# Order of the VectorE work in the last slot of each batch, and the number of pipeline slots, in a raw-semaphore RWKV + MoE post-LN kernel

A Trainium2 kernel in raw Bass, reviewed for correctness before it was run.

## The reference

~~~python
import numpy as np
import jax
import jax.numpy as jnp
def _softmax(x, axis=-1):
    return jax.nn.softmax(x, axis=axis)
def _gelu(x):
    return jax.nn.gelu(x, approximate=True)
def _silu(x):
    return jax.nn.silu(x)
def _sigmoid(x):
    return jax.nn.sigmoid(x)
def _layernorm(x, axis=-1, eps=1e-05):
    m = jnp.mean(x, axis=axis, keepdims=True)
    v = jnp.var(x, axis=axis, keepdims=True)
    return (x - m) / jnp.sqrt(v + eps)
def _scatter_add(tgt, idx, src, axis=0):
    return tgt.at[idx].add(src)
def _segment_sum(src, seg, n):
    return jax.ops.segment_sum(src, seg, n)
kernel_name = 'mk_seq_postln_d1_jaxref_r4_98ecc4'
def setup_inputs(seed: int=0):
    np.random.seed(seed)
    _w = jnp.asarray
    def _L0_attn_setup():
        import jax, jax.numpy as jnp
        import numpy as np
        B, T, H = (4, 512, 512)
        def _wkv(time_decay, time_first, k, v):
            td = -jnp.exp(time_decay.astype(jnp.float32))
            tf = time_first.astype(jnp.float32)
            kT = jnp.swapaxes(k, 0, 1).astype(jnp.float32)
            vT = jnp.swapaxes(v, 0, 1).astype(jnp.float32)
            bd = (k.shape[0], k.shape[2])
            init = (jnp.zeros(bd, jnp.float32), jnp.zeros(bd, jnp.float32), jnp.full(bd, -1e+38, jnp.float32))
            def step(carry, kv_t):
                num, den, mx = carry
                kt, vt = kv_t
                mfo = jnp.maximum(mx, kt + tf)
                e1 = jnp.exp(mx - mfo)
                e2 = jnp.exp(kt + tf - mfo)
                out = (e1 * num + e2 * vt) / (e1 * den + e2)
                mfs = jnp.maximum(mx + td, kt)
                e1s = jnp.exp(mx + td - mfs)
                e2s = jnp.exp(kt - mfs)
                return ((e1s * num + e2s * vt, e1s * den + e2s, mfs), out)
            _, outT = jax.lax.scan(step, init, (kT, vT))
            return jnp.swapaxes(outT, 0, 1).astype(k.dtype)
        key = jax.random.key(seed)
        ks = jax.random.split(key, 10)
        s = 0.02
        return {'hidden': jax.random.normal(ks[0], (B, T, H), jnp.float32), 'time_decay': jax.random.normal(ks[1], (H,), jnp.float32), 'time_first': jax.random.normal(ks[2], (H,), jnp.float32), 'time_mix_key': jax.random.uniform(ks[3], (1, 1, H), jnp.float32), 'time_mix_value': jax.random.uniform(ks[4], (1, 1, H), jnp.float32), 'time_mix_receptance': jax.random.uniform(ks[5], (1, 1, H), jnp.float32), 'Wk': jax.random.normal(ks[6], (H, H), jnp.float32) * s, 'Wv': jax.random.normal(ks[7], (H, H), jnp.float32) * s, 'Wr': jax.random.normal(ks[8], (H, H), jnp.float32) * s, 'Wo': jax.random.normal(ks[9], (H, H), jnp.float32) * s}
    _L0_attn_in = _L0_attn_setup()
    def _L0_ffn_setup():
        import jax, jax.numpy as jnp
        import numpy as np
        H = 512
        E = 8
        K = 2
        I = 16
        key = jax.random.key(seed)
        k1, k2, k3, k4 = jax.random.split(key, 4)
        B, T = (2, 1024)
        x = jax.random.normal(k1, (B, T, H), dtype=jnp.float32)
        router_w = jax.random.normal(k2, (E, H), dtype=jnp.float32) / np.sqrt(H)
        down_w = jax.random.normal(k3, (E, I, H), dtype=jnp.float32) / np.sqrt(H)
        up_w = jax.random.normal(k4, (E, H, I), dtype=jnp.float32) / np.sqrt(I)
        return {'x': x, 'router_w': router_w, 'down_w': down_w, 'up_w': up_w}
    _L0_ffn_in = _L0_ffn_setup()
    _d = {'L0_attn_hidden': _L0_attn_in['hidden'], 'L0_attn_time_decay': _L0_attn_in['time_decay'], 'L0_attn_time_first': _L0_attn_in['time_first'], 'L0_attn_time_mix_key': _L0_attn_in['time_mix_key'], 'L0_attn_time_mix_value': _L0_attn_in['time_mix_value'], 'L0_attn_time_mix_receptance': _L0_attn_in['time_mix_receptance'], 'L0_attn_Wk': _L0_attn_in['Wk'], 'L0_attn_Wv': _L0_attn_in['Wv'], 'L0_attn_Wr': _L0_attn_in['Wr'], 'L0_attn_Wo': _L0_attn_in['Wo'], 'L0_ffn_router_w': _L0_ffn_in['router_w'], 'L0_ffn_down_w': _L0_ffn_in['down_w'], 'L0_ffn_up_w': _L0_ffn_in['up_w']}
    _x0 = _d['L0_attn_hidden']
    _d['L0_attn_hidden'] = jax.random.normal(jax.random.fold_in(jax.random.key(seed), 1), (8, 512, 512), dtype=_x0.dtype)
    del _x0
    return _d
def reference(L0_attn_hidden, L0_attn_time_decay, L0_attn_time_first, L0_attn_time_mix_key, L0_attn_time_mix_value, L0_attn_time_mix_receptance, L0_attn_Wk, L0_attn_Wv, L0_attn_Wr, L0_attn_Wo, L0_ffn_router_w, L0_ffn_down_w, L0_ffn_up_w):
    def _L0_attn_ref(hidden, time_decay, time_first, time_mix_key, time_mix_value, time_mix_receptance, Wk, Wv, Wr, Wo):
        import jax, jax.numpy as jnp
        import numpy as np
        B, T, H = (4, 512, 512)
        def _wkv(time_decay, time_first, k, v):
            td = -jnp.exp(time_decay.astype(jnp.float32))
            tf = time_first.astype(jnp.float32)
            kT = jnp.swapaxes(k, 0, 1).astype(jnp.float32)
            vT = jnp.swapaxes(v, 0, 1).astype(jnp.float32)
            bd = (k.shape[0], k.shape[2])
            init = (jnp.zeros(bd, jnp.float32), jnp.zeros(bd, jnp.float32), jnp.full(bd, -1e+38, jnp.float32))
            def step(carry, kv_t):
                num, den, mx = carry
                kt, vt = kv_t
                mfo = jnp.maximum(mx, kt + tf)
                e1 = jnp.exp(mx - mfo)
                e2 = jnp.exp(kt + tf - mfo)
                out = (e1 * num + e2 * vt) / (e1 * den + e2)
                mfs = jnp.maximum(mx + td, kt)
                e1s = jnp.exp(mx + td - mfs)
                e2s = jnp.exp(kt - mfs)
                return ((e1s * num + e2s * vt, e1s * den + e2s, mfs), out)
            _, outT = jax.lax.scan(step, init, (kT, vT))
            return jnp.swapaxes(outT, 0, 1).astype(k.dtype)
        shifted = jnp.pad(hidden, ((0, 0), (1, 0), (0, 0)))[:, :-1]
        key = hidden * time_mix_key + shifted * (1.0 - time_mix_key)
        value = hidden * time_mix_value + shifted * (1.0 - time_mix_value)
        rec = hidden * time_mix_receptance + shifted * (1.0 - time_mix_receptance)
        k = key @ Wk
        v = value @ Wv
        r = jax.nn.sigmoid(rec @ Wr)
        rwkv = _wkv(time_decay, time_first, k, v)
        return r * rwkv @ Wo
    def _L0_ffn_ref(x, router_w, down_w, up_w):
        import jax, jax.numpy as jnp
        import numpy as np
        H = 512
        E = 8
        K = 2
        I = 16
        logits = jnp.einsum('bth,eh->bte', x, router_w)
        weights = jax.nn.softmax(logits, axis=-1)
        top_w, top_idx = jax.lax.top_k(weights, K)
        topk_mask = jnp.sum(jax.nn.one_hot(top_idx, E, dtype=x.dtype), axis=-2)
        gate = weights * topk_mask
        h = jnp.einsum('bth,eih->beti', x, down_w)
        a = jax.nn.silu(h)
        expert_out = jnp.einsum('beti,ehi->beth', a, up_w)
        out = jnp.einsum('beth,bte->bth', expert_out, gate)
        return out
    x = L0_attn_hidden
    x = _layernorm(x + _L0_attn_ref(x, L0_attn_time_decay, L0_attn_time_first, L0_attn_time_mix_key, L0_attn_time_mix_value, L0_attn_time_mix_receptance, L0_attn_Wk, L0_attn_Wv, L0_attn_Wr, L0_attn_Wo), axis=-1)
    x = _layernorm(x + _L0_ffn_ref(x, L0_ffn_router_w, L0_ffn_down_w, L0_ffn_up_w), axis=-1)
    return x
_drawn_inputs = setup_inputs
def setup_inputs(seed=0):
    import zlib
    import numpy as np
    out = dict(_drawn_inputs(seed))
    spreads = {}
    factors = {'L0_attn_time_mix_key': 4.851,
     'L0_attn_time_mix_receptance': 5.471,
     'L0_attn_Wk': 3.529,
     'L0_attn_Wr': 3.493,
     'L0_attn_time_first': 3.13}
    for name, (base, spread) in spreads.items():
        noise = np.random.default_rng([zlib.crc32(name.encode()), seed]).standard_normal(out[name].shape)
        drawn = base * np.exp(spread * noise) if base else spread * noise
        out[name] = jnp.asarray(drawn.astype(out[name].dtype))
    for name, factor in factors.items():
        out[name] = (out[name] * factor).astype(out[name].dtype)
    return out
~~~

## The kernel before

This version deadlocked:

~~~text
DeadlockException: Deadlock detected!
simulate(): machine quiescent with 12 timeline(s) still parked — deadlock:
  core 0 I-1845: parked on SemWait { wait: SyncWait { sync_type: semaphore, id: 151, ant_name: Some("s_rw"), wait_mode: sem_ge_imm, wait_value: Some(2), wait_reg: None }, receive_overhead_ns: 8 }
  core 0 I-1847: parked on DeviceAcquire { device: Engine { engine: Activation, component: WAIT_STAGE }, role: OTHER, parts: DeviceParts { mask: 65535, mode: 0 } }
  core 0 I-1849: parked on DeviceAcquire { device: Engine { engine: Activation, component: WAIT_STAGE }, role: OTHER, parts: DeviceParts { mask: 65535, mode: 0 } }
  core 0 I-253: parked on SemWait { wait: SyncWait { sync_type: semaphore, id: 126, ant_name: Some("s_lo"), wait_mode: sem_ge_imm, wait_value: Some(16), wait_reg: None }, receive_overhead_ns: 12 }
  core 0 I-3084: parked on SemWait { wait: SyncWait { sync_type: semaphore, id: 126, ant_name: Some("s_lo"), wait_mode: sem_ge_imm, wait_value: Some(13), wait_reg: None }, receive_overhead_ns: 7 }
  core 0 I-3086: parked on DeviceAcquire { device: Engine { engine: DVE, component: WAIT_STAGE }, role: OTHER, parts: DeviceParts { mask: 65535, mode: 0 } }
  core 0 I-4846: parked on SemWait { wait: SyncWait { sync_type: semaphore, id: 125, ant_name: Some("s_hi"), wait_mode: sem_ge_imm, wait_value: Some(13), wait_reg: None }, receive_overhead_ns: 35 }
[cut]
~~~

~~~python
from contextlib import ExitStack
import concourse.bass as bass
from concourse import mybir
F32 = mybir.dt.float32
F32R = mybir.dt.float32r
ALU = mybir.AluOpType
ACT = mybir.ActivationFunctionType
AX = mybir.AxisListType
NB, T, H = 8, 512, 512
C = H // 128
NT = T // 128
E, I = 8, 16
EI = E * I
HD = EI + E
U = NB * C
NEG = -1e38
EPS = 1e-5
TABLES = "natural_log_exp_and_others"
def rwkv_moe_postln(nc, x, xt, vec, wk, wv, wr, wo, dr, up, tri, out):
    with ExitStack() as ctx:
        def sb(name, shape, dt=F32):
            return ctx.enter_context(nc.sbuf_tensor(name, shape, dt))
        def bank(name, n=1):
            return ctx.enter_context(nc.psum_tensor(name, [128, 512 * n], F32))
        def sem(name):
            return ctx.enter_context(nc.semaphore(name))
        WKH, WKL = sb("WKH", [128, C, H], F32R), sb("WKL", [128, C, H], F32R)
        WVH, WVL = sb("WVH", [128, C, H], F32R), sb("WVL", [128, C, H], F32R)
        WR, WO = sb("WR", [128, C, H]), sb("WO", [128, C, H])
        DR = sb("DR", [128, C, HD])
        UP = sb("UP", [128, H])
        IDN = sb("IDN", [128, 128])
        TRI = sb("TRI", [128, E * E])
        VEC = sb("VEC", [128, 5, C])
        CST = sb("CST", [128, 6, C])
        XT = [sb(f"XT{i}", [128, C, T + 1]) for i in range(2)]
        XN = [sb(f"XN{i}", [128, NT, H]) for i in range(2)]
        D = sb("D", [128, C, T])
        KT = [sb(f"KT{i}", [128, T]) for i in range(2)]
        KH, KL = sb("KH", [128, C, T], F32R), sb("KL", [128, C, T], F32R)
        VH, VL = sb("VH", [128, C, T], F32R), sb("VL", [128, C, T], F32R)
        REC = sb("REC", [128, C, T])
        M = sb("M", [128, T + 1])
        W = [sb(f"W{i}", [128, T]) for i in range(2)]
        EX = [sb(f"EX{i}", [128, 4, T]) for i in range(2)]
        NUM = [sb(f"NUM{i}", [128, T + 1]) for i in range(2)]
        DEN = [sb(f"DEN{i}", [128, T + 1]) for i in range(2)]
        TT = [sb(f"TT{i}", [128, T]) for i in range(2)]
        NN = [sb(f"NN{i}", [128, T]) for i in range(2)]
        RW = [sb(f"RW{i}", [128, C, T]) for i in range(2)]
        X1T = sb("X1T", [128, C, T])
        S1, S2 = X1T[:, 0, :], X1T[:, 1, :]
        GT, EQ = X1T[:, 2, 0:256], X1T[:, 2, 256:512]
        HS = sb("HS", [128, NT, HD])
        AGT = sb("AGT", [128, T])
        GS = sb("GS", [128, 3, NT * E])
        GM = sb("GM", [128, 3, NT])
        LN = [[sb(f"ST{i}", [128, NT, 6]), sb(f"MV{i}", [128, NT, 2]), sb(f"LV{i}", [128, NT]),
               sb(f"RS{i}", [128, NT]), sb(f"NM{i}", [128, NT])] for i in range(2)]
        PK, PR = bank("PK"), bank("PR")
        PV = [bank("PV0"), bank("PV1")]
        PY = bank("PY", 2)
        PX = [bank("PX0"), bank("PX1")]
        TD, TF, NTD, CC, NCC = (CST[:, i, :] for i in range(5))
        ONE, EPC = CST[:, 5, 0:1], CST[:, 5, 1:2]
        def sems(names):
            return {n: sem("s_" + n) for n in names.split()}
        q = sems("vec wst0 wst1 wr wo dr up tri out0 out1 xt0 xt1 xn0 xn1 "
                 "cst cm idn etd td cc hw lw z0 "
                 "d kt hi lo rec k v r m w rl ex1 ex2 den p dd num a bb c e ab n t g ln q f rw "
                 "wo_ res st ag lv rs nm nrm tr x1t h hc gx gm gd gr gs gw gt ge gq ga gk gg "
                 "sa se sl sn sq sg sh agd agt agc up_ res2 st2 ag2 lv2 rs2 nm2 nrm2")
        block = ctx.enter_context(nc.Block())
        SLOTS = range(U + 6)
        def unit(u):
            return 0 <= u < U
        def batch(b):
            return 0 <= b < NB
        @block.sync
        def _(eng):
            def load_xt(b):
                if b >= 2:
                    eng.wait_ge(q["rec"], C * (b - 1))
                eng.dma_start(XT[b % 2][:, :, 1:T + 1], xt[b].rearrange("(c p) t -> p c t", p=128))\
                   .then_inc(q[f"xt{b % 2}"], 16)
            def load_xn(b):
                if b >= 2:
                    eng.wait_ge(q[f"out{b % 2}"], 16 * (b // 2))
                eng.dma_start(XN[b % 2][:, :, :], x[b].rearrange("(n p) h -> p n h", p=128))\
                   .then_inc(q[f"xn{b % 2}"], 16)
            def store(b):
                eng.wait_ge(q["nrm2"], NT * (b + 1))
                eng.dma_start(out[b].rearrange("(n p) h -> p n h", p=128), XN[b % 2][:, :, :])\
                   .then_inc(q[f"out{b % 2}"], 16)
            def load_w(dst, src, s):
                eng.dma_start(dst[:, :, :], src.rearrange("(c p) n -> p c n", p=128)).then_inc(q[s], 16)
            eng.dma_start(VEC[:, :, :], vec).then_inc(q["vec"], 16)
            load_xt(0)
            load_w(RW[0], wk, "wst0")
            load_w(RW[1], wv, "wst1")
            load_w(WR, wr, "wr")
            load_xt(1)
            load_w(WO, wo, "wo")
            load_w(DR, dr, "dr")
            eng.dma_start(UP[:, :], up).then_inc(q["up"], 16)
            eng.dma_start(TRI[:, :], tri).then_inc(q["tri"], 16)
            load_xn(0)
            load_xn(1)
            for b in range(NB):
                if b + 2 < NB:
                    load_xt(b + 2)
                if b >= 2:
                    store(b - 2)
                    load_xn(b)
            store(NB - 2)
            store(NB - 1)
            for i in range(2):
                eng.wait_ge(q[f"out{i}"], 16 * (NB // 2))
        @block.tensor
        def _(eng):
            def split(dst, ah, al, bh, bl, j):
                o = slice(128 * j, 128 * j + 128)
                terms = [(ah, bh), (al, bh), (ah, bl)]
                for i, (w_, m_) in enumerate(terms):
                    for c in range(C):
                        last = eng.matmul(dst[:, :], w_[:, c, o], m_[:, c, :],
                                          start=(i == 0 and c == 0), stop=(i == 2 and c == C - 1))
                return last
            def kvr(u):
                b, j = divmod(u, C)
                if u == 0:
                    eng.wait_ge(q["hw"], 1)
                    eng.wait_ge(q["lw"], 1)
                if j == 0:
                    eng.wait_ge(q["lo"], 8 * b + C)
                eng.wait_ge(q["w"], u)
                split(PK, WKH, WKL, KH, KL, j).then_inc(q["k"], 1)
                if u == 0:
                    eng.wait_ge(q["hw"], 2)
                    eng.wait_ge(q["lw"], 2)
                if j == 0:
                    eng.wait_ge(q["lo"], 8 * b + 2 * C)
                if u >= 2:
                    eng.wait_ge(q["bb"], u - 1)
                split(PV[u % 2], WVH, WVL, VH, VL, j).then_inc(q["v"], 1)
                if u == 0:
                    eng.wait_ge(q["wr"], 16)
                if j == 0:
                    eng.wait_ge(q["rec"], C * (b + 1))
                eng.wait_ge(q["n"], u)
                for c in range(C):
                    last = eng.matmul(PR[:, :], WR[:, c, 128 * j:128 * j + 128], REC[:, c, :],
                                      start=(c == 0), stop=(c == C - 1))
                last.then_inc(q["r"], 1)
            def project(t):
                b, n = divmod(t, NT)
                if n == 0:
                    eng.wait_ge(q["rw"], C * (b + 1))
                    eng.wait_ge(q["hc"], b)
                    if b == 0:
                        eng.wait_ge(q["wo"], 16)
                if n >= 2:
                    eng.wait_ge(q["res"], t - 1)
                for c in range(C):
                    last = eng.matmul(PY[:, 512 * (t % 2):512 * (t % 2) + 512],
                                      RW[b % 2][:, c, 128 * n:128 * n + 128], WO[:, c, :],
                                      start=(c == 0), stop=(c == C - 1))
                last.then_inc(q["wo_"], 1)
            def turn(t):
                b, n = divmod(t, NT)
                if t == 0:
                    eng.wait_ge(q["idn"], 1)
                if n == 0:
                    eng.wait_ge(q["res2"], NT * b)
                if n >= 2:
                    eng.wait_ge(q["x1t"], t - 1)
                eng.wait_ge(q["nrm"], t + 1)
                for c in range(C):
                    last = eng.transpose(PX[t % 2][:, 128 * c:128 * c + 128],
                                         XN[b % 2][:, n, 128 * c:128 * c + 128], IDN[:, :])
                last.then_inc(q["tr"], 1)
            def hidden(t):
                b, n = divmod(t, NT)
                if t == 0:
                    eng.wait_ge(q["dr"], 16)
                if n == 0:
                    eng.wait_ge(q["res"], NT * (b + 1))
                eng.wait_ge(q["x1t"], t + 1)
                o = 512 * (n // 2) + HD * (n % 2)
                for c in range(C):
                    last = eng.matmul(PY[:, o:o + HD], X1T[:, c, 128 * n:128 * n + 128], DR[:, c, :],
                                      start=(c == 0), stop=(c == C - 1))
                last.then_inc(q["h"], 1)
            def ffn_up(b):
                eng.wait_ge(q["agd"], b + 1)
                for n in range(NT):
                    last = eng.transpose(PX[0][:, 128 * n:128 * n + 128], S2[:, 128 * n:128 * n + 128],
                                         IDN[:, :])
                last.then_inc(q["agt"], 1)
                eng.wait_ge(q["agc"], b + 1)
                if b == 0:
                    eng.wait_ge(q["up"], 16)
                for n in range(NT):
                    t = NT * b + n
                    if n >= 2:
                        eng.wait_ge(q["res2"], t - 1)
                    eng.matmul(PX[(n + 1) % 2][:, :], AGT[:, 128 * n:128 * n + 128], UP[:, :],
                               start=True, stop=True).then_inc(q["up_"], 1)
            for s in SLOTS:
                b, j = divmod(s, C)
                if unit(s):
                    kvr(s)
                if j == 0 and batch(b - 2):
                    ffn_up(b - 2)
                if j in (1, 2) and batch(b - 1):
                    for n in range(2):
                        project(NT * (b - 1) + 2 * (j - 1) + n)
                if j == 3 and batch(b - 1):
                    t = NT * (b - 1)
                    turn(t)
                    turn(t + 1)
                    turn(t + 2)
                    hidden(t)
                    turn(t + 3)
                    for n in range(1, NT):
                        hidden(t + n)
        @block.scalar
        def _(eng):
            eng.preload_act_table_set(TABLES)
            def act(s, *a, **k):
                eng.activation(*a, **k).then_inc(q[s], 1)
            def decay_gates(u):
                j, w, ex = u % C, W[u % 2], EX[u % 2]
                eng.wait_ge(q["w"], u + 1)
                if u >= 2:
                    eng.wait_ge(q["c"], u - 1)
                    eng.wait_ge(q["e"], u - 1)
                if u == 0:
                    eng.wait_ge(q["cc"], 2)
                act("rl", ex[:, 0, :], w[:, :], ACT.Relu, bias=NCC[:, j:j + 1])
                act("rl", ex[:, 1, :], w[:, :], ACT.Relu, bias=CC[:, j:j + 1], scale=-1.0)
                act("rl", ex[:, 2, :], w[:, :], ACT.Relu)
                act("rl", ex[:, 3, :], w[:, :], ACT.Relu, scale=-1.0)
            def decay_exps(u):
                ex = EX[u % 2]
                eng.wait_ge(q["rl"], 4 * u + 2)
                act("ex1", ex[:, 0:2, :], ex[:, 0:2, :], ACT.Exp, scale=-1.0)
                eng.wait_ge(q["rl"], 4 * u + 4)
                act("ex2", ex[:, 2:4, :], ex[:, 2:4, :], ACT.Exp, scale=-1.0)
            def receptance(u):
                eng.wait_ge(q["r"], u + 1)
                if u >= 2:
                    eng.wait_ge(q["q"], u - 1)
                act("ab", TT[u % 2][:, :], PR[:, :], ACT.Abs)
                if u >= 2:
                    eng.wait_ge(q["rw"], u - 1)
                act("n", NN[u % 2][:, :], PR[:, :], ACT.Relu, scale=-1.0)
                eng.wait_ge(q["ab"], u + 1)
                act("t", TT[u % 2][:, :], TT[u % 2][:, :], ACT.Exp, scale=-1.0)
            def log_g(u):
                eng.wait_ge(q["g"], u + 1)
                act("ln", TT[u % 2][:, :], TT[u % 2][:, :], ACT.Ln)
            def factor(u):
                eng.wait_ge(q["q"], u + 1)
                act("f", NN[u % 2][:, :], NN[u % 2][:, :], ACT.Exp, scale=-1.0)
            def highs(b, val):
                for c in range(C):
                    i = 8 * b + C * val + c
                    eng.wait_ge(q["kt"], i + 1)
                    if c == 0:
                        eng.wait_ge(q["v" if val else "k"], C * b)
                    act("hi", (VH if val else KH)[:, c, :], KT[i % 2][:, :], ACT.Copy)
            def rstd(b, k):
                x_ = "2" if k else ""
                _, mv, lv, rs, _ = LN[k]
                eng.wait_ge(q["ag" + x_], NT * (b + 1))
                act("lv" + x_, lv[:, :], mv[:, :, 1], ACT.Ln, bias=EPC)
                eng.wait_ge(q["lv" + x_], b + 1)
                act("rs" + x_, rs[:, :], lv[:, :], ACT.Exp, scale=-0.5)
            def normalise(b, k):
                x_ = "2" if k else ""
                _, _, _, rs, nm = LN[k]
                eng.wait_ge(q["nm" + x_], b + 1)
                for n in range(NT):
                    act("nrm" + x_, XN[b % 2][:, n, :], XN[b % 2][:, n, :], ACT.Identity,
                        bias=nm[:, n:n + 1], scale=rs[:, n:n + 1])
            def turned(t):
                b, n = divmod(t, NT)
                eng.wait_ge(q["tr"], t + 1)
                if n == 0:
                    eng.wait_ge(q["agt"], b)
                act("x1t", X1T[:, :, 128 * n:128 * n + 128],
                    PX[t % 2][:, :].rearrange("p (c t) -> p c t", c=C), ACT.Copy)
            def ffn_in(b):
                eng.wait_ge(q["h"], NT * (b + 1))
                eng.wait_ge(q["agd"], b)
                act("hc", HS[:, :, :].rearrange("p (a n) h -> p a (n h)", a=2),
                    PY[:, :].rearrange("p (a h) -> p a h", a=2)[:, :, 0:2 * HD], ACT.Copy)
                hid = HS[:, :, 0:EI]
                s1, s2 = (s.rearrange("p (n h) -> p n h", n=NT) for s in (S1, S2))
                eng.wait_ge(q["hc"], b + 1)
                act("sa", s1, hid, ACT.Abs)
                act("sn", s2, hid, ACT.Relu, scale=-1.0)
                eng.wait_ge(q["sa"], b + 1)
                act("se", S1, S1, ACT.Exp, scale=-1.0)
                eng.wait_ge(q["gd"], b + 1)
                act("gx", GS[:, 0, :], GS[:, 0, :], ACT.Exp)
                eng.wait_ge(q["se"], b + 1)
                act("sl", S1, S1, ACT.Ln, bias=ONE)
            def ffn_mid(b):
                eng.wait_ge(q["sq"], b + 1)
                act("sg", S1, S1, ACT.Exp, scale=-1.0)
            def ffn_out(b):
                eng.wait_ge(q["agt"], b + 1)
                eng.wait_ge(q["up_"], NT * b)
                act("agc", AGT[:, :], PX[0][:, :], ACT.Copy)
            eng.wait_ge(q["vec"], 16)
            act("etd", NTD, VEC[:, 0, :], ACT.Exp)
            eng.wait_ge(q["wst0"], 16)
            act("hw", WKH[:, :, :], RW[0][:, :, :], ACT.Copy)
            highs(0, 0)
            eng.wait_ge(q["wst1"], 16)
            act("hw", WVH[:, :, :], RW[1][:, :, :], ACT.Copy)
            highs(0, 1)
            for s in SLOTS:
                b, j = divmod(s, C)
                if unit(s - 2):
                    log_g(s - 2)
                if j == 0 and batch(b - 2):
                    ffn_in(b - 2)
                if j == 2 and batch(b - 2):
                    normalise(b - 2, 1)
                if unit(s):
                    decay_gates(s)
                if unit(s - 2):
                    factor(s - 2)
                if unit(s):
                    decay_exps(s)
                if j == 0 and batch(b - 2):
                    ffn_mid(b - 2)
                if j == 1 and batch(b - 2):
                    rstd(b - 2, 1)
                if j == 3 and batch(b - 1):
                    rstd(b - 1, 0)
                if j == 3 and batch(b + 1):
                    highs(b + 1, 0)
                if j == 3 and batch(b - 1):
                    normalise(b - 1, 0)
                if unit(s):
                    receptance(s)
                if j == 0 and batch(b - 2):
                    ffn_out(b - 2)
                if j == 3 and batch(b + 1):
                    highs(b + 1, 1)
                if j == 3 and batch(b - 1):
                    for n in range(NT):
                        turned(NT * (b - 1) + n)
        @block.vector
        def _(eng):
            def scan_max(u):
                j = u % C
                eng.wait_ge(q["k"], u + 1)
                eng.wait_ge(q["w"], u)
                eng.tensor_tensor_scan(M[:, 1:T + 1], TD[:, j:j + 1].to_broadcast([128, T]), PK[:, :], NEG,
                                       ALU.add, ALU.max).then_inc(q["m"], 1)
                eng.wait_ge(q["m"], u + 1)
                if u >= 2:
                    eng.wait_ge(q["rl"], 4 * (u - 1))
                eng.scalar_tensor_tensor(out=W[u % 2][:, :], in0=PK[:, :], scalar=VEC[:, 1, j:j + 1],
                                         in1=M[:, 0:T], op0=ALU.add, op1=ALU.subtract).then_inc(q["w"], 1)
            def sums(u):
                ex, num, den, pv = EX[u % 2], NUM[u % 2], DEN[u % 2], PV[u % 2]
                eng.wait_ge(q["ex1"], u + 1)
                eng.tensor_tensor_scan(den[:, 1:T + 1], ex[:, 0, :], ex[:, 1, :], 0.0, ALU.mult, ALU.add)\
                   .then_inc(q["den"], 1)
                eng.wait_ge(q["v"], u + 1)
                eng.wait_ge(q["den"], u + 1)
                eng.tensor_tensor(ex[:, 1, :], ex[:, 1, :], pv[:, :], ALU.mult).then_inc(q["p"], 1)
                eng.wait_ge(q["ex2"], u + 1)
                eng.tensor_tensor(den[:, 0:T], ex[:, 2, :], den[:, 0:T], ALU.mult).then_inc(q["dd"], 1)
                eng.wait_ge(q["p"], u + 1)
                eng.tensor_tensor_scan(num[:, 1:T + 1], ex[:, 0, :], ex[:, 1, :], 0.0, ALU.mult, ALU.add)\
                   .then_inc(q["num"], 1)
                eng.wait_ge(q["num"], u + 1)
                eng.tensor_tensor(num[:, 0:T], ex[:, 2, :], num[:, 0:T], ALU.mult).then_inc(q["a"], 1)
                eng.wait_ge(q["a"], u + 1)
                eng.tensor_tensor(ex[:, 2, :], ex[:, 3, :], pv[:, :], ALU.mult).then_inc(q["bb"], 1)
                eng.wait_ge(q["bb"], u + 1)
                eng.tensor_tensor(num[:, 0:T], num[:, 0:T], ex[:, 2, :], ALU.add).then_inc(q["c"], 1)
            def gate(u):
                eng.wait_ge(q["e"], u + 1)
                eng.wait_ge(q["t"], u + 1)
                eng.scalar_tensor_tensor(out=TT[u % 2][:, :], in0=TT[u % 2][:, :], scalar=1.0,
                                         in1=DEN[u % 2][:, 0:T], op0=ALU.add, op1=ALU.mult)\
                   .then_inc(q["g"], 1)
            def weigh(u):
                b, j = divmod(u, C)
                eng.wait_ge(q["f"], u + 1)
                eng.wait_ge(q["c"], u + 1)
                if j == 0 and b >= 2:
                    eng.wait_ge(q["wo_"], NT * (b - 1))
                if u == 0:
                    eng.wait_ge(q["lw"], 2)
                eng.tensor_tensor(RW[b % 2][:, j, :], NUM[u % 2][:, 0:T], NN[u % 2][:, :], ALU.mult)\
                   .then_inc(q["rw"], 1)
            def mixes(b, which):
                xs = XT[b % 2]
                for c in range(C):
                    i = 8 * b + C * which + c
                    eng.wait_ge(q["d"], C * b + c + 1)
                    if which < 2:
                        if i >= 2:
                            eng.wait_ge(q["lo"], i - 1)
                        dst, s = KT[i % 2][:, :], "kt"
                    else:
                        if c == 0:
                            eng.wait_ge(q["r"], C * b)
                        dst, s = REC[:, c, :], "rec"
                    eng.scalar_tensor_tensor(out=dst, in0=D[:, c, :], scalar=VEC[:, 2 + which, c:c + 1],
                                             in1=xs[:, c, 0:T], op0=ALU.mult, op1=ALU.add)\
                       .then_inc(q[s], 1)
            def residual(t, k):
                x_ = "2" if k else ""
                b, n = divmod(t, NT)
                st, mv, *_ = LN[k]
                xn = XN[b % 2][:, n, :]
                if k == 0:
                    if n == 0:
                        eng.wait_ge(q[f"xn{b % 2}"], 16 * (b // 2 + 1))
                    eng.wait_ge(q["wo_"], t + 1)
                    y = PY[:, 512 * (t % 2):512 * (t % 2) + 512]
                else:
                    eng.wait_ge(q["up_"], t + 1)
                    y = PX[(n + 1) % 2][:, :]
                eng.tensor_tensor(xn, xn, y, ALU.add).then_inc(q["res" + x_], 1)
            def stats(t, k):
                x_ = "2" if k else ""
                b, n = divmod(t, NT)
                st, mv, *_ = LN[k]
                xn = XN[b % 2][:, n, :]
                eng.wait_ge(q["res" + x_], t + 1)
                eng.bn_stats(st[:, n, :], xn).then_inc(q["st" + x_], 1)
            def moments(t, k):
                x_ = "2" if k else ""
                b, n = divmod(t, NT)
                st, mv, *_ = LN[k]
                eng.wait_ge(q["st" + x_], t + 1)
                if n == 0:
                    eng.wait_ge(q["lv" + x_], b)
                eng.bn_aggr(mv[:, n, :], st[:, n, :]).then_inc(q["ag" + x_], 1)
            def offsets(b, k):
                x_ = "2" if k else ""
                _, mv, _, rs, nm = LN[k]
                eng.wait_ge(q["rs" + x_], b + 1)
                eng.wait_ge(q["nrm" + x_], NT * b)
                eng.scalar_tensor_tensor(out=nm[:, :], in0=mv[:, :, 0], scalar=-1.0, in1=rs[:, :],
                                         op0=ALU.mult, op1=ALU.mult).then_inc(q["nm" + x_], 1)
            def row(k):
                return GS[:, k, :].rearrange("p (n e) -> p n e", n=NT)
            def over(a):
                return a.unsqueeze(2).to_broadcast([128, NT, E])
            def gate_max(b):
                lg = HS[:, :, EI:HD]
                eng.wait_ge(q["hc"], b + 1)
                eng.tensor_reduce(GM[:, 0, :], lg, AX.X, ALU.max).then_inc(q["gm"], 1)
                eng.wait_ge(q["gm"], b + 1)
                eng.tensor_tensor(row(0), lg, over(GM[:, 0, :]), ALU.subtract).then_inc(q["gd"], 1)
            def gate_top(b):
                def pick(a, k):
                    return row(1).unsqueeze(k).to_broadcast([128, NT, E, E])
                gt, eq = (g.rearrange("p (n e f) -> p n e f", n=NT, e=E) for g in (GT, EQ))
                tri = TRI[:, :].rearrange("p (e f) -> p e f", e=E).unsqueeze(1).to_broadcast([128, NT, E, E])
                eng.wait_ge(q["gx"], b + 1)
                eng.tensor_reduce(GM[:, 1, :], row(0), AX.X, ALU.add).then_inc(q["gs"], 1)
                eng.wait_ge(q["gs"], b + 1)
                eng.reciprocal(GM[:, 2, :], GM[:, 1, :]).then_inc(q["gr"], 1)
                eng.wait_ge(q["gr"], b + 1)
                eng.tensor_tensor(row(1), row(0), over(GM[:, 2, :]), ALU.mult).then_inc(q["gw"], 1)
                eng.wait_ge(q["gw"], b + 1)
                if b == 0:
                    eng.wait_ge(q["tri"], 16)
                eng.tensor_tensor(eq, pick(row(1), 2), pick(row(1), 3), ALU.is_equal).then_inc(q["ge"], 1)
                eng.tensor_tensor(gt, pick(row(1), 2), pick(row(1), 3), ALU.is_gt).then_inc(q["gt"], 1)
                eng.wait_ge(q["ge"], b + 1)
                eng.tensor_tensor(EQ, EQ, tri, ALU.mult).then_inc(q["gq"], 1)
                eng.wait_ge(q["gq"], b + 1)
                eng.wait_ge(q["gt"], b + 1)
                eng.tensor_tensor(GT, GT, EQ, ALU.add).then_inc(q["ga"], 1)
                eng.wait_ge(q["ga"], b + 1)
                eng.tensor_reduce(row(2), gt, AX.X, ALU.add).then_inc(q["gk"], 1)
                eng.wait_ge(q["gk"], b + 1)
                eng.scalar_tensor_tensor(out=GS[:, 2, :], in0=GS[:, 2, :], scalar=2.0, in1=GS[:, 1, :],
                                         op0=ALU.is_lt, op1=ALU.mult).then_inc(q["gg"], 1)
            def silu_log(b):
                eng.wait_ge(q["sl"], b + 1)
                eng.wait_ge(q["sn"], b + 1)
                eng.tensor_tensor(S1, S1, S2, ALU.add).then_inc(q["sq"], 1)
            def silu_gate(b):
                s1 = S1.rearrange("p (n h) -> p n h", n=NT)
                eng.wait_ge(q["sg"], b + 1)
                eng.tensor_tensor(s1, s1, HS[:, :, 0:EI], ALU.mult).then_inc(q["sh"], 1)
                eng.wait_ge(q["sh"], b + 1)
                eng.wait_ge(q["gg"], b + 1)
                a = S1.rearrange("p (n i) -> p n i", i=I)
                o = S2.rearrange("p (n i) -> p n i", i=I)
                eng.tensor_tensor(o, a, GS[:, 2, :].unsqueeze(2).to_broadcast([128, NT * E, I]), ALU.mult)\
                   .then_inc(q["agd"], 1)
            eng.memset(M[:, 0:1], NEG).then_inc(q["z0"], 1)
            for i in range(2):
                eng.memset(NUM[i][:, 0:1], 0.0).then_inc(q["z0"], 1)
                eng.memset(DEN[i][:, 0:1], 0.0).then_inc(q["z0"], 1)
            eng.memset(ONE, 1.0).then_inc(q["z0"], 1)
            eng.memset(EPC, EPS).then_inc(q["z0"], 1)
            eng.wait_ge(q["z0"], 7)
            eng.wait_ge(q["etd"], 1)
            eng.tensor_scalar(TD, NTD, -1.0, None, ALU.mult).then_inc(q["td"], 1)
            eng.wait_ge(q["td"], 1)
            eng.tensor_tensor(CC, TD, VEC[:, 1, :], ALU.add).then_inc(q["cc"], 1)
            eng.wait_ge(q["cc"], 1)
            eng.tensor_scalar(NCC, CC, -1.0, None, ALU.mult).then_inc(q["cc"], 1)
            mixes(0, 0)
            for i, (h, l) in enumerate(((WKH, WKL), (WVH, WVL))):
                eng.wait_ge(q["hw"], i + 1)
                eng.tensor_tensor(l[:, :, :], RW[i][:, :, :], h[:, :, :].bitcast(F32), ALU.subtract)\
                   .then_inc(q["lw"], 1)
                mixes(0, i + 1)
            for s in SLOTS:
                b, j = divmod(s, C)
                if j == 0 and batch(b - 2):
                    gate_max(b - 2)
                if j == 1 and batch(b - 2):
                    for n in range(NT):
                        residual(NT * (b - 2) + n, 1)
                        if n:
                            stats(NT * (b - 2) + n - 1, 1)
                    stats(NT * (b - 2) + NT - 1, 1)
                    for n in range(NT):
                        moments(NT * (b - 2) + n, 1)
                if j in (2, 3) and batch(b - 1):
                    t = NT * (b - 1) + 2 * (j - 2)
                    for f in (residual, stats, moments):
                        for n in range(2):
                            f(t + n, 0)
                if unit(s):
                    scan_max(s)
                if j == 3 and batch(b + 1):
                    mixes(b + 1, 0)
                if j == 3 and batch(b - 1):
                    offsets(b - 1, 0)
                if j == 1 and batch(b - 2):
                    offsets(b - 2, 1)
                if j == 0 and batch(b - 2):
                    gate_top(b - 2)
                    silu_log(b - 2)
                if unit(s - 1):
                    sums(s - 1)
                if j == 0 and batch(b - 2):
                    silu_gate(b - 2)
                if j == 3 and batch(b + 1):
                    mixes(b + 1, 1)
                if unit(s - 2):
                    weigh(s - 2)
                if unit(s - 1):
                    gate(s - 1)
                if j == 3 and batch(b + 1):
                    mixes(b + 1, 2)
        @block.gpsimd
        def _(eng):
            def difference(b, c):
                if b == 0 and c == 0:
                    eng.wait_ge(q["cm"], 2)
                if c == 0:
                    eng.wait_ge(q[f"xt{b % 2}"], 16 * (b // 2 + 1))
                    eng.wait_ge(q["rec"], C * b)
                eng.tensor_tensor(D[:, c, :], XT[b % 2][:, c, 1:T + 1], XT[b % 2][:, c, 0:T], ALU.subtract)\
                   .then_inc(q["d"], 1)
            def lows(b, val):
                hi, lo = (VH, VL) if val else (KH, KL)
                for c in range(C):
                    i = 8 * b + C * val + c
                    eng.wait_ge(q["hi"], i + 1)
                    eng.tensor_tensor(lo[:, c, :], KT[i % 2][:, :], hi[:, c, :].bitcast(F32), ALU.subtract)\
                       .then_inc(q["lo"], 1)
            def denominator(u):
                eng.wait_ge(q["dd"], u + 1)
                eng.wait_ge(q["ex2"], u + 1)
                eng.tensor_tensor(DEN[u % 2][:, 0:T], DEN[u % 2][:, 0:T], EX[u % 2][:, 3, :], ALU.add)\
                   .then_inc(q["e"], 1)
            def exponent(u):
                eng.wait_ge(q["ln"], u + 1)
                eng.wait_ge(q["n"], u + 1)
                eng.tensor_tensor(NN[u % 2][:, :], TT[u % 2][:, :], NN[u % 2][:, :], ALU.add)\
                   .then_inc(q["q"], 1)
            for i in range(2):
                eng.memset(XT[i][:, :, 0:1], 0.0).then_inc(q["cm"], 1)
            for c in range(C):
                difference(0, c)
            lows(0, 0)
            lows(0, 1)
            eng.memset(IDN[:, :], 0.0).then_inc(q["cm"], 1)
            eng.wait_ge(q["cm"], 3)
            eng.affine_select(out=IDN[:, :], in_=IDN[:, :], compare_op=ALU.not_equal, fill=1.0, base=0,
                              pattern=[[-1, 128]], channel_multiplier=1).then_inc(q["idn"], 1)
            for s in SLOTS:
                b, j = divmod(s, C)
                if unit(s - 2):
                    exponent(s - 2)
                if j < 3 and batch(b + 1):
                    for c in ((0, 1), (2,), (3,))[j]:
                        difference(b + 1, c)
                if j == 3 and batch(b + 1):
                    lows(b + 1, 0)
                if unit(s - 1):
                    denominator(s - 1)
                if j == 3 and batch(b + 1):
                    lows(b + 1, 1)
def kernel(L0_attn_hidden, L0_attn_time_decay, L0_attn_time_first, L0_attn_time_mix_key,
           L0_attn_time_mix_value, L0_attn_time_mix_receptance, L0_attn_Wk, L0_attn_Wv, L0_attn_Wr,
           L0_attn_Wo, L0_ffn_router_w, L0_ffn_down_w, L0_ffn_up_w):
    import numpy as np
    import concourse.bacc as bacc
    from concourse.bass_utils import run_bass_kernel_spmd
    x = np.ascontiguousarray(L0_attn_hidden)
    rows = [np.asarray(a).reshape(C, 128) for a in
            (L0_attn_time_decay, L0_attn_time_first, L0_attn_time_mix_key, L0_attn_time_mix_value,
             L0_attn_time_mix_receptance)]
    down = np.asarray(L0_ffn_down_w).reshape(EI, H)
    arrays = {
        "x": x,
        "xt": np.ascontiguousarray(x.transpose(0, 2, 1)),
        "vec": np.ascontiguousarray(np.stack(rows).transpose(2, 0, 1)),
        "wk": np.ascontiguousarray(L0_attn_Wk),
        "wv": np.ascontiguousarray(L0_attn_Wv),
        "wr": np.ascontiguousarray(L0_attn_Wr),
        "wo": np.ascontiguousarray(L0_attn_Wo),
        "dr": np.ascontiguousarray(np.concatenate([down, np.asarray(L0_ffn_router_w)]).T),
        "up": np.ascontiguousarray(np.asarray(L0_ffn_up_w).transpose(0, 2, 1).reshape(EI, H)),
        "tri": np.broadcast_to(np.tril(np.ones((E, E), np.float32), -1).reshape(1, E * E), (128, E * E)).copy(),
    }
    nc = bacc.Bacc("TRN2", target_bir_lowering=False, num_devices=1)
    args = [nc.dram_tensor("in_" + n, a.shape, mybir.dt.from_np(a.dtype), kind="ExternalInput").ap()
            for n, a in arrays.items()]
    out = nc.dram_tensor("out_0", (NB, T, H), F32, kind="ExternalOutput").ap()
    rwkv_moe_postln(nc, *args, out)
    r = run_bass_kernel_spmd(nc, [{"in_" + n: a for n, a in arrays.items()}], core_ids=[0])
    return r.results[0]["out_0"]
~~~

## The change

The kernel software-pipelines 32 (batch, channel-block) units over five engines with hand-placed semaphores. The projections, the two layer norms and the MoE of earlier batches are folded into the slots of later ones. In the slot that prepares the next batch, VectorE now finishes `weigh(s - 2)` and `gate(s - 1)` before it forms the value mix and the receptance mix. The slot range grows by one, so that the final normalisation of the last batch has a slot.

~~~diff
--- before.py
+++ after.py
@@ -70,9 +70,9 @@
                  "d kt hi lo rec k v r m w rl ex1 ex2 den p dd num a bb c e ab n t g ln q f rw "
                  "wo_ res st ag lv rs nm nrm tr x1t h hc gx gm gd gr gs gw gt ge gq ga gk gg "
                  "sa se sl sn sq sg sh agd agt agc up_ res2 st2 ag2 lv2 rs2 nm2 nrm2")
         block = ctx.enter_context(nc.Block())
-        SLOTS = range(U + 6)
+        SLOTS = range(U + 7)
         def unit(u):
             return 0 <= u < U
         def batch(b):
             return 0 <= b < NB
@@ -555,15 +555,14 @@
                 if unit(s - 1):
                     sums(s - 1)
                 if j == 0 and batch(b - 2):
                     silu_gate(b - 2)
-                if j == 3 and batch(b + 1):
-                    mixes(b + 1, 1)
                 if unit(s - 2):
                     weigh(s - 2)
                 if unit(s - 1):
                     gate(s - 1)
                 if j == 3 and batch(b + 1):
+                    mixes(b + 1, 1)
                     mixes(b + 1, 2)
         @block.gpsimd
         def _(eng):
             def difference(b, c):
~~~

## The check

The check is the build for the chip, then a run in the instruction-level simulator with its race detector on. The run must end, and the outputs must be finite and agree with the reference within bounds. The ways it can end:

A. it passes
B. a data race: two accesses to the same memory (SBUF, PSUM or DRAM) that nothing orders, a PSUM bank conflict among them
C. a semaphore race: a wait that different increments can meet, or an increment or clear that is not ordered with a wait and can change what the wait sees
D. deadlock or hang: instructions wait on each other for ever, whether the build finds the cycle, the simulator stops, or the run times out
E. NaN or inf turns up in an output or on the way
F. wrong values: finite, but they differ from the reference by more than the check allows
G. a read of memory that was never written or still holds another tile's data, or an access out of bounds
H. the build refuses the kernel: no space, an operand or instruction that the hardware rules do not allow, or a check of the builder such as low-precision accumulation
I. the chip stops the program with an error

## The review, before the run

**The old cycle.** In slot 3, ScalarE sat in `receptance(3)` at `eng.wait_ge(q["rw"], u - 1)`, needing rw 2 from `weigh(1)`. VectorE sat before that in `mixes(1, 1)`, where i=14 needs lo 13. GpSimd needed hi 13 from `highs(1, 1)`, which ScalarE issues after `receptance(3)`.

**Slot s=4b+3 now.**
- `weigh(s-2)` needs f(s-2). ScalarE issues `factor` before `receptance`, and its q comes from `exponent(s-2)`, first in the GpSimd slot.
- `gate(s-1)` needs e(s-1), which sits between the two `lows` calls on GpSimd, and t(s-1) from the previous slot.
- `mixes(b+1, 1)` at c=0 needs lo 8(b+1)+3, which `lows(b+1, 0)` supplies. At c=2 it needs 8(b+1)+5, fed by `highs(b+1, 1)`. ScalarE reaches that once `receptance(s)` has rw s-1, which is now issued earlier on VectorE.
- `mixes(b+1, 2)` needs r 4(b+1) from `kvr(s)`, which waits only for n(s-1). No cycle remains.
- TensorE's `turn` waits on nrm, issued before `receptance`. `turned` follows `highs(b+1, 1)`, whose v comes from `kvr(s)`, ahead of the turns.

**Other slots.**
- j=0: hc, gd, gx, sl, sq, sg, agd, agt, agc runs forward. `ffn_mid` precedes `receptance`, so `weigh` behind `silu_gate` is reachable.
- j=1: TensorE may stall in `ffn_up` on res2, but the VectorE work ahead of `residual(…, 1)` needs no later TensorE work. `project` waits for rw 4b, given by `weigh(4b-1)` in that slot.
- j=2: `project` for n=2,3 waits for res of n=0,1, which VectorE issues before `scan_max`.

**Tail.** `normalise(7, 1)` falls at b=9, j=2, which is s=38. `range(39)` includes it; the old range stopped at 37 and `store(7)` would have waited for nrm2 32 for ever. No other stage fires in s=38. Each out semaphore receives four stores, 64, as the last wait asks.

**Buffers.**
- KT: lo i-1 covers the reader two back. KH/VH are guarded by k/v ≥ C·b, REC by r, D by rec.
- XT: `load_xt(b)` waits rec C(b-1). rec is the last reader in VectorE order, also after the move.
- EX by c and e, W by rl, TT by q, NN by rw, RW by wo_, with `lw` covering the weight staging.
- X1T shares bytes with S1, S2, GT and EQ. h orders the TensorE reads before `sa`/`sn`, and gx comes later on ScalarE. agt, behind agd and gg, orders the next `turned`.
- HS: `hc` waits agd. XN: reload follows the store through out.

**PSUM.** Eight banks in all. PK waits w, PR waits n, PV waits bb(u-2). PY waits res and hc. PX waits x1t, agc and res2. `hidden` packs 2×136 columns per bank; its groups run one after another, and as the Trainium skill's PSUM page says, a start clears bits and not data.

**DMA semaphores.** xt, xn and out are split by parity, and each reload is ordered after the wait on the load before it.

**Numerics.**
- At t=0 W is about 1e38, so EX row 2 is exactly 0. This also zeroes the stale DEN and NUM column 0 when the buffers return.
- DEN ≥ 1, so `Ln` is safe.
- Sigmoid, SiLU and rstd through Exp/Ln are algebraically right, and the tie rule with strict `tril` matches `top_k`.
- A near-tie in the router could flip an expert, but it would need a logit gap near rounding size.

**Least trusted.** The j=3 handshake among VectorE, ScalarE and GpSimd deserves the least trust. Next is the FFN and layer-norm code, which the deadlocked run never reached. There `eng.tensor_tensor(EQ, EQ, tri, ALU.mult)` pairs a flat 256 with a [4,8,8] view. Counts and order agree, and this line was already built.

Chances: A 0.86, B 0.03, C 0.01, D 0.04, E 0.01, F 0.03, G 0.005, H 0.01, I 0.005.
Forecast: A

## The result

The version passed the check.

## Why

**The slot-3 handshake.** The earlier run decides what was broken. Its ScalarE wait is `s_rw` for 2. `receptance(u)` waits for `u - 1`, so this is u=3.

Before the change, the code order in slot 3 was:
- ScalarE: `receptance(3)`, then `highs(1, 1)`.
- VectorE: `mixes(1, 1)`, then `weigh(1)`, the source of rw 2.
- GpSimd: `lows(1, 0)`, `denominator(2)`, `lows(1, 1)`.

The waits then closed:
- ScalarE waited for VectorE's `weigh(1)`.
- VectorE was parked on `s_lo` 13. That is the wait `eng.wait_ge(q["lo"], i - 1)` at i=14, the third step of `mixes(1, 1)`, and it waits for `lows(1, 1)`.
- `lows(1, 1)` starts at i=12 and was parked on `s_hi` 13, which comes from `highs(1, 1)`, behind `receptance(3)`.
- TensorE, parked on `s_lo` 16 in `kvr(4)`, was only a victim.

With `weigh(s - 2)` ahead of `mixes(b + 1, 1)`, the rw edge no longer depends on `lows(b + 1, 1)`. `mixes(b + 1, 0)`, still ahead of `weigh`, waits for lo counts only up to those of `lows(b + 1, 0)`, whose `highs(b + 1, 0)` ScalarE issues before `receptance`, and for d from `difference(b + 1, c)` in GpSimd's earlier slots.

**Nothing ahead of the moved mix needs it.**
- `weigh(s - 2)` needs f. ScalarE issues `factor` before `receptance`, from `exponent(s - 2)`, first in GpSimd's slot.
- `gate(s - 1)` needs e from `denominator(s - 1)`, which precedes `lows(b + 1, 1)`, and t from the previous slot.
- A small slip here would be to put `denominator` after `lows(b + 1, 1)`. Then `gate` would wait for lows that wait, through hi, for kt from a mix behind `gate`, and the program would hang again (not run).

**Buffers after the move.**
- The two KT buffers are still guarded by `eng.wait_ge(q["lo"], i - 1)`, which covers the use two steps earlier.
- VH is overwritten only after `eng.wait_ge(q["v" if val else "k"], C * b)`.
- `mixes(b + 1, 2)` stays the last reader of XT, so rec still releases XT to `load_xt`.

**The tail.** U is 32. `normalise(7, 1)` needs b - 2 = 7 and j == 2, so s = 38. `range(U + 6)` ends at 37, `range(U + 7)` at 38. Under the old range nrm2 would stop at 28, while `store(7)` waits for `NT * (b + 1)` = 32. The earlier run stopped long before this, so that second hang was not run on its own.

**Code the earlier run never reached.** `project`, `turn`, `hidden` and all of the FFN first execute in this version, so only this pass bears on them.
- X1T shares its bytes with S1, S2, GT and EQ. The h wait in `ffn_in` puts the TensorE reads before the overwrite. `eng.wait_ge(q["agt"], b)` in `turned` puts the reads of S2 before the next batch.
- Two groups of 136 columns share each PY bank in `hidden`. They run one after another, and by the Trainium skill's PSUM page a start clears status bits, not data.

**Numbers.** M starts at `NEG`, so W is about 1e38 in column 0 and the decay exponential of row 2 is 0 there. This removes whatever finite value a reused NUM or DEN column 0 holds. The denominator contains a term of weight 1, so the `ACT.Ln` in `log_g` gets no zero.

**Not settled.** The pass shows no error margin. It does not show how close any router tie came, nor whether every wait is needed.

## On a chip

The Trainium skill's ScalarE page gives exp a fit budget of 400 ULP, and this kernel builds its sigmoid, SiLU and reciprocal square root from Exp and Ln, and its softmax from Exp. How long the kernel takes on a chip rests on nothing shown.

## The review in hindsight

The review forecast A and was right. The deciding step was the rebuilt cycle: it turned `s_rw` 2 into `receptance(3)` and `s_lo` 13 into i=14, then walked slot 4b+3 again with the new VectorE order and found that neither `weigh` nor `gate` needs the moved mix.

The second deciding step was the tail count, s=38 against a range that stopped at 37. That showed the added slot to be necessary: reordering alone would have left `store(7)` short of nrm2.

One statement is loose. For r it says `kvr(s)` "waits only for n(s-1)". `kvr` also waits for `q["w"]` at u and, from u=2, for `q["bb"]` at u - 1. Where j is 0 it waits for lo and rec as well. The conclusion stands: in slot 4b+3 j is 3, w of s comes from `scan_max(s - 1)`, and bb of s - 1 from `sums(s - 2)`, both in VectorE's previous slot.

## What to carry to other kernels

When a hand-synchronised kernel deadlocks, turn each parked wait value back into a call and a loop index. Then list, for each engine, what stands before and after that call in code order. A reordering is a fix only if everything now ahead of the moved block can finish without it, on every engine. Recount the pipeline's last slot as well, since an early deadlock can hide a drain that is one slot too short.
